# A change to a kernel

A Trainium2 kernel in Tile. Each change is traced through the code before it is run; then its result is given, and at the end why.

## The inputs

From the reference program:

~~~python
kernel_name = 'mk_decoder_preln_d4_seqx_r8_cc23e3'
~~~

The reference program's inputs, by name, type and shape:

~~~text
x: float32 [16, 100, 128]
ctx_768: float32 [16, 1444, 96]
mask_BxS_bf1: bool [16, 100]
mask_BxS2_bf1: bool [16, 1444]
L0_attn_ln_g: float32 [128]
L0_attn_ln_b: float32 [128]
L0_attn_w_qkv: float32 [384, 128]
L0_attn_b_qkv: float32 [384]
L0_attn_w_ent: float32 [1, 128]
L0_attn_b_ent: float32 [1]
L0_attn_w_out: float32 [128, 128]
L0_attn_b_out: float32 [128]
L0_xattn_Wq: float32 [128, 1024]
L0_xattn_Wk: float32 [96, 1024]
L0_xattn_Wv: float32 [96, 1024]
L0_xattn_Wo: float32 [1024, 128]
L0_xattn_bo: float32 [128]
L0_ffn_gate_w: float32 [128, 8]
L0_ffn_gate_b: float32 [8]
L0_ffn_w1: float32 [8, 128, 512]
L0_ffn_w3: float32 [8, 128, 512]
L0_ffn_w2: float32 [8, 512, 128]
L1_attn_w_attn: float32 [384, 128]
L1_attn_w_proj: float32 [128, 128]
L1_xattn_Wq: float32 [128, 128]
L1_xattn_bq: float32 [128]
L1_xattn_Wk: float32 [128, 96]
L1_xattn_bk: float32 [128]
L1_xattn_Wv: float32 [128, 96]
L1_xattn_bv: float32 [128]
L1_ffn_gate_w: float32 [16, 128]
L1_ffn_expert_bias: float32 [16]
L1_ffn_w1: float32 [16, 64, 128]
L1_ffn_b1: float32 [16, 64]
L1_ffn_w2: float32 [16, 128, 64]
L1_ffn_b2: float32 [16, 128]
L1_ffn_w3: float32 [16, 64, 128]
L1_ffn_b3: float32 [16, 64]
L1_ffn_sw1: float32 [128, 128]
L1_ffn_sb1: float32 [128]
L1_ffn_sw2: float32 [128, 128]
L1_ffn_sb2: float32 [128]
L1_ffn_sw3: float32 [128, 128]
L1_ffn_sb3: float32 [128]
L2_attn_q1_w: float32 [128, 128]
L2_attn_q2_w: float32 [128, 128]
L2_attn_k1_w: float32 [128, 128]
L2_attn_k2_w: float32 [128, 128]
L2_attn_v_w: float32 [256, 128]
L2_attn_c_w: float32 [128, 256]
L2_attn_subln_w: float32 [16]
L2_attn_lq1: float32 [8]
L2_attn_lk1: float32 [8]
L2_attn_lq2: float32 [8]
L2_attn_lk2: float32 [8]
L2_attn_bn_gamma: float32 [128]
L2_attn_bn_beta: float32 [128]
L2_xattn_wq: float32 [128, 128]
L2_xattn_bq: float32 [128]
L2_xattn_wk: float32 [96, 128]
L2_xattn_bk: float32 [128]
L2_xattn_wv: float32 [96, 128]
L2_xattn_bv: float32 [128]
L2_xattn_wo: float32 [128, 128]
L2_xattn_bo: float32 [128]
L2_ffn_router_w: float32 [8, 128]
L2_ffn_router_b: float32 [8]
L2_ffn_w1: float32 [8, 128, 512]
L2_ffn_b1: float32 [8, 512]
L2_ffn_w2: float32 [8, 512, 128]
L2_ffn_b2: float32 [8, 128]
L2_ffn_gamma: float32 [128]
L2_ffn_beta: float32 [128]
L3_attn_Wq: float32 [128, 128]
L3_attn_bq: float32 [128]
L3_attn_Wk: float32 [128, 128]
L3_attn_bk: float32 [128]
L3_attn_Wv: float32 [128, 128]
L3_attn_bv: float32 [128]
L3_attn_Wo: float32 [128, 128]
L3_attn_bo: float32 [128]
L3_xattn_Wq: float32 [128, 128]
L3_xattn_Wk: float32 [96, 128]
L3_xattn_Wv: float32 [96, 128]
L3_xattn_W_film_in: float32 [128, 256]
L3_xattn_b_film_in: float32 [256]
L3_xattn_W_film_out: float32 [128, 256]
L3_xattn_b_film_out: float32 [256]
L3_xattn_g_norm_in: float32 [128]
L3_xattn_b_norm_in: float32 [128]
L3_xattn_g_norm_out: float32 [128]
L3_xattn_b_norm_out: float32 [128]
L3_xattn_g_ffn: float32 [128]
L3_xattn_b_ffn: float32 [128]
L3_xattn_W1: float32 [128, 512]
L3_xattn_b1: float32 [512]
L3_xattn_W2: float32 [512, 128]
L3_xattn_b2: float32 [128]
L3_xattn_log_dt: float32 [128]
L3_xattn_A_re: float32 [128, 64]
L3_xattn_A_im: float32 [128, 64]
L3_xattn_C_re: float32 [128, 64]
L3_xattn_C_im: float32 [128, 64]
L3_xattn_D_skip: float32 [128]
L3_xattn_mod_gate: float32 []
L3_ffn_wg: float32 [8, 128]
L3_ffn_bg: float32 [8]
L3_ffn_Wgate: float32 [8, 512, 128]
L3_ffn_Wup: float32 [8, 512, 128]
L3_ffn_Wdown: float32 [8, 128, 512]
~~~

## The kernel

This version passes the check below. Parts that the changes do not touch are left out, as marked.

~~~python
import math
from contextlib import ExitStack
from itertools import chain
import numpy as np
import concourse.bass as bass
import concourse.tile as tile
from concourse import bass_utils, mybir
F32 = mybir.dt.float32
U8 = mybir.dt.uint8
I32 = mybir.dt.int32
BF16 = mybir.dt.bfloat16
AF = mybir.ActivationFunctionType
ALU = mybir.AluOpType
AX = mybir.AxisListType
PSUM = bass.MemoryType.PSUM
B, S, D = 16, 100, 128
NT = B * S
G4 = 4 * S
NG = B // 4
VW = 188
CK = 1444
CD = 96
CA = CD + 1
NCH = 12
CKP = NCH * 128
NTL = (2 * NT + 8 * 127) // 128
# ... lines 27 to 34 left out
    at, n = {}, 0
    for name, a in parts:
        at[name] = (n, a.shape[axis])
# ... lines 38 to 52 left out
    cn = np.zeros((B, CKP, CA), f)
# ... lines 54 to 59 left out
    rest = tm[4 * np.arange(NG)[None, :] + np.arange(128)[:, None] // 32, 68 + np.arange(128)[:, None] % 32]
# ... lines 61 to 76 left out
    cols = [
        ("l0_g", col(i["L0_attn_ln_g"])), ("l0_b", col(i["L0_attn_ln_b"])),
        ("l0_bqk", col(i["L0_attn_b_qkv"][:256])),
        ("l1_b1", np.concatenate([col(i["L1_ffn_b1"]), col(i["L1_ffn_sb1"])], axis=1)),
        ("l1_b3", np.concatenate([col(i["L1_ffn_b3"]), col(i["L1_ffn_sb3"])], axis=1)),
        ("l2_bng", col(i["L2_attn_bn_gamma"])), ("l2_bnb", col(i["L2_attn_bn_beta"])),
# ... lines 83 to 105 left out
    e8, be = np.arange(8), np.arange(128)
# ... lines 107 to 109 left out
    same = be[:, None] % 8 == be[None, :] % 8
# ... lines 111 to 190 left out
class Decoder:
    def __init__(self, tc, ctx, ins, at, out):
        self.tc, self.nc, self.ins, self.out = tc, tc.nc, ins, out
        self.rat, self.cat, self.kat, self.wat, self.xat = at
        nc = self.nc
        cp = self.cp = ctx.enter_context(tc.tile_pool(name="const", bufs=1))
        self.fw = ctx.enter_context(tc.tile_pool(name="fw", bufs=1))
        self.X = cp.tile([S, B, D], F32, name="X")
        def room(name, rows=128):
# ... lines 200 to 203 left out
        self.cst, self.colv, self.rowv, self.wts = room("cst"), room("colv"), room("rowv", S), room("wts")
# ... lines 205 to 218 left out
        self.ident = self.k("ident")
        self.kern = None
        self.XN = cp.tile([S, B, D], F32, name="XN")
        self.XT = cp.tile([128, NT], F32, name="XT")
# ... lines 223 to 230 left out
        self.a_mv = cp.tile([S, B, 2], F32, name="a_mv")
        self.a_rs = cp.tile([S, B], F32, name="a_rs")
# ... lines 233 to 236 left out
    def c(self, n, j=0, w=1):
        a, _ = self.cat[n]
        return self.colv[:, a + j : a + j + w]
    def r(self, n):
        a, w = self.rat[n]
        return self.rowv[:, a : a + w]
    def w(self, n, lo=0, width=None):
        a, w = self.wat[n]
        return self.wts[:, a + lo : a + (w if width is None else lo + width)]
# ... lines 246 to 248 left out
    def ln(self, pool, src, dst, eps):
        nc = self.nc
        st = pool.tile([S, B, 6], F32, tag="ln_st", name="ln_st")
        mv = pool.tile([S, B, 2], F32, tag="ln_mv", name="ln_mv")
        for b in range(B):
            nc.vector.bn_stats(st[:, b, :], src[:, b, :])
            nc.vector.bn_aggr(mv[:, b, :], st[:, b, :])
        sd = pool.tile([S, B], F32, tag="ln_sd", name="ln_sd")
        nc.scalar.activation(sd, mv[:, :, 1], AF.Sqrt, bias=self.eps[eps][:S])
        rs = pool.tile([S, B], F32, tag="ln_rs", name="ln_rs")
        nc.vector.reciprocal(rs, sd)
        for b in range(B):
            eng = nc.gpsimd if b % 2 else nc.vector
            eng.tensor_scalar(dst[:, b, :], src[:, b, :], mv[:, b, 0:1], rs[:, b : b + 1], ALU.subtract, ALU.mult)
    def turn(self, psp, src, dst, scale=None, bias=None):
        nc = self.nc
        for g in range(NG):
            ps = psp.tile([128, 512], F32, tag="ps", name="ps_turn")
            for j in range(4):
                nc.tensor.transpose(ps[:, j * S : (j + 1) * S], src[:, 4 * g + j, :], self.ident[:S, :S])
            o = dst[:, g * G4 : (g + 1) * G4]
            if scale is None:
                self.copy(o, ps[:, :G4])
            else:
                nc.vector.tensor_scalar(o, ps[:, :G4], scale, bias, ALU.mult, ALU.add)
    def ahead(self, g, psp, tag="ps", pin=lambda i: i):
        nc = self.nc
        self.stats4(g, self.X, pin)
        yield
        self.norm4(g, self.X, self.XN, pin)
        yield
        ps = psp.tile([128, 512], F32, tag=tag, name="ps_turn")
        for j in range(4):
            pin(nc.tensor.transpose(ps[:, j * S : (j + 1) * S], self.XN[:, 4 * g + j, :], self.ident[:S, :S]))
        pin(self.copy(self.XT[:, g * G4 : (g + 1) * G4], ps[:, :G4]))
    def stats4(self, g, src, pin=lambda i: i, bias=1e-5, scale=None):
        nc, cols = self.nc, slice(4 * g, 4 * g + 4)
        for b in range(4 * g, 4 * g + 4):
            pin(nc.vector.bn_stats(self.a_st[:, b, :], src[:, b, :]))
            pin(nc.vector.bn_aggr(self.a_mv[:, b, :], self.a_st[:, b, :]))
        v = self.a_mv[:, cols, 1]
        if scale is not None:
            pin(nc.vector.tensor_scalar(v, v, scale, None, ALU.mult))
        self.root(self.a_rs[:, cols], v, bias, ALU.add, pin)
    def norm4(self, g, src, dst, pin=lambda i: i):
        for b in range(4 * g, 4 * g + 4):
            pin(self.nc.vector.tensor_scalar(dst[:, b, :], src[:, b, :], self.a_mv[:, b, 0:1], self.a_rs[:, b : b + 1],
                                             ALU.subtract, ALU.mult))
    def root(self, out, v, c, op, pin=lambda i: i):
        shape = list(out.shape)
        pin(self.nc.gpsimd.tensor_scalar(out, v, c, None, op))
        m = self.mhalf[: shape[0]].to_broadcast(shape) if len(shape) == 2 else self.mhalf[: shape[0]].unsqueeze(2).to_broadcast(shape)
        pin(self.nc.gpsimd.tensor_tensor(out, out, m, ALU.pow))
    def at_once(self, g, psp, tag="ps"):
        for _ in self.ahead(g, psp, tag):
            pass
    def add_rows(self, dst, row):
        self.nc.gpsimd.tensor_tensor(dst, dst, row.unsqueeze(1).to_broadcast([S, B, D]), ALU.add)
    def attn(self, pools, units, halves, mode, finish, prep):
        nc, tc = self.nc, self.tc
        wp, w1, psS, psT, psO = pools
        pin = tc.keep_in_program_order
        mm = lambda *a, **k: pin(nc.tensor.matmul(*a, **k))
        turn = lambda o, i: pin(nc.tensor.transpose(o, i, self.ident[: i.shape[0], : i.shape[0]]))
        mask = self.k("tri3" if mode == "clip" else "tri")[:S].unsqueeze(1).to_broadcast([S, 4, S])
        so = self.k("so")
        N = len(units)
        kbs, scs, pts, oss, fin = {}, {}, {}, {}, {}
        later = self.later = []
        def masked(i):
            _, k, cols, _ = units[i]
# ... lines 320 to 322 left out
        def scores(i, g):
            q, _, cols, _ = units[i]
# ... lines 325 to 352 left out
            ps = psT.tile([128, 512], F32, tag="ps", name="ps_pt")
# ... lines 354 to 363 left out
                ps = psO.tile([128, 512], F32, tag="po", name="ps_pv")
# ... lines 365 to 374 left out
            ps = psO.tile([128, 512], F32, tag="po", name="ps_so")
# ... lines 376 to 384 left out
        for _ in prep(0):
# ... lines 386 to 413 left out
    def attn_layer(self, pools, qT, kT, va, mode, wo, scale, prep):
        nc = self.nc
        wp, w1, psS, psT, psO = pools
# ... lines 417 to 421 left out
            ps = psT.tile([128, 512], F32, tag="ps", name="ps_ot")
# ... lines 423 to 426 left out
            pr = psO.tile([128, 512], F32, tag="po", name="ps_out")
# ... lines 428 to 432 left out
    def project(self, psp, g, wt, dst, bias=None, scale=1.0):
        nc, cols = self.nc, slice(g * G4, (g + 1) * G4)
        ps = psp.tile([128, 512], F32, tag="ps", name="ps_proj")
# ... lines 436 to 443 left out
        ps = psp.tile([128, 512], F32, tag="po", name="ps_v")
# ... lines 445 to 449 left out
    def attn_pools(self, st):
        tc = self.tc
        wp = st.enter_context(tc.tile_pool(name="wp", bufs=2))
        w1 = st.enter_context(tc.tile_pool(name="w1", bufs=1))
        psS = st.enter_context(tc.tile_pool(name="psS", bufs=3, space=PSUM))
        psT = st.enter_context(tc.tile_pool(name="psT", bufs=2, space=PSUM))
        psO = st.enter_context(tc.tile_pool(name="psO", bufs=3, space=PSUM))
        return wp, w1, psS, psT, psO
    def l0_attn(self):
        nc = self.nc
        with ExitStack() as st:
            wp, w1, psS, psT, psO = pools = self.attn_pools(st)
# ... lines 462 to 472 left out
            def prep(g):
                bs = slice(4 * g, 4 * g + 4)
# ... lines 475 to 477 left out
                ps = psT.tile([128, 512], F32, tag="ps", name="ps_turn")
                for j in range(4):
                    nc.tensor.transpose(ps[:, j * S : (j + 1) * S], self.XN[:, 4 * g + j, :], self.ident[:S, :S])
                nc.scalar.activation(self.XT[:, g * G4 : (g + 1) * G4], ps[:, :G4], AF.Identity, bias=self.c("l0_b"),
                                     scale=self.c("l0_g"))
# ... lines 483 to 488 left out
                ps = psO.tile([128, 512], F32, tag="po", name="ps_g")
# ... lines 490 to 509 left out
        nc.vector.tensor_reduce(s, src, AX.X, ALU.add, apply_absolute_value=True)
# ... lines 511 to 513 left out
        ps = psM.tile([128, 512], F32, tag="ps", name="ps_q")
# ... lines 515 to 529 left out
    def l1_attn(self):
        with ExitStack() as st:
            wp, w1, psS, psT, psO = pools = self.attn_pools(st)
# ... lines 533 to 541 left out
    def l2_attn(self):
        nc = self.nc
        with ExitStack() as st:
            wp, w1, psS, psT, psO = pools = self.attn_pools(st)
            XT = self.XT
# ... lines 547 to 551 left out
            room = self.fw.tile([128, 12288], F32, tag="big", name="l2_qk")
# ... lines 553 to 563 left out
                    ps = psO.tile([128, 512], F32, tag="po", name="ps_v")
# ... lines 565 to 587 left out
            ys = {}
# ... lines 589 to 612 left out
            def ended(g, mm, turn):
                bs = slice(4 * g, 4 * g + 4)
# ... lines 615 to 624 left out
                        ps = psT.tile([128, 512], F32, tag="ps", name="ps_ot")
# ... lines 626 to 630 left out
                        pr = psO.tile([128, 512], F32, tag="po", name="ps_out")
# ... lines 632 to 644 left out
    def l3_attn(self):
        nc = self.nc
        with ExitStack() as st:
            wp, w1, psS, psT, psO = pools = self.attn_pools(st)
# ... lines 649 to 655 left out
            def prep(g):
                bs = slice(4 * g, 4 * g + 4)
# ... lines 658 to 674 left out
                    ps = psT.tile([128, 512], F32, tag="ps", name="ps_turn")
# ... lines 676 to 680 left out
    def xattn_weights(self, tag, nh, d, scale, xw, psA, extra=0):
        nc, at = self.nc, self.xat[tag]
        raw = self.fw.tile([128, 12288], F32, tag="big", name=f"{tag}_raw")
        n = self.ins[tag].shape[-1]
        nc.sync.dma_start(out=raw[:d, :n], in_=self.ins[tag])
        v = {}
        for key, (a, w) in at.items():
            v[key] = raw[:d, a : a + w].rearrange("p (h e) -> p h e", h=nh)
        wqk = xw.tile([128, nh, CA], F32, name=f"{tag}_wqk")
        for h0 in range(0, nh, 5):
            m = min(5, nh - h0)
            ps = psA.tile([128, 512], F32, tag="ps", name="ps_w")
            for j in range(m):
                nc.tensor.matmul(ps[:, j * CA : (j + 1) * CA], lhsT=v["q"][:, h0 + j, :], rhs=v["k"][:, h0 + j, :],
                                 start=True, stop=True)
            nc.scalar.mul(wqk[:, h0 : h0 + m, :].rearrange("p h e -> p (h e)"), ps[:, : m * CA], scale)
        cq = xw.tile([CA, nh], F32, name=f"{tag}_cq")
        if "bq" in v:
            ps = psA.tile([128, 512], F32, tag="ps", name="ps_w")
            for h in range(nh):
                nc.tensor.matmul(ps[:CA, h : h + 1], lhsT=v["k"][:, h, :], rhs=v["bq"][:, h, :], start=True, stop=True)
            nc.vector.tensor_scalar(cq, ps[:CA, :nh], scale, None, ALU.mult)
        else:
            nc.vector.memset(cq, 0.0)
        if "o" not in v:
            return wqk, cq, None
        wvo = xw.tile([CA, nh, D + extra], F32, name=f"{tag}_wvo")
        for h0 in range(0, nh, 4):
            m = min(4, nh - h0)
            ps = psA.tile([128, 512], F32, tag="ps", name="ps_w")
            for j in range(m):
                nc.tensor.matmul(ps[:CA, j * D : (j + 1) * D], lhsT=v["v"][:, h0 + j, :], rhs=v["o"][:, h0 + j, :],
                                 start=True, stop=True)
            self.copy(wvo[:, h0 : h0 + m, :D], ps[:CA, : m * D].rearrange("p (h e) -> p h e", h=m))
        return wqk, cq, wvo
    def queries(self, b, nh, wqk, cq, wp, psA, bufs=2):
# ... lines 717 to 720 left out
            ps = psA.tile([128, 512], F32, tag="ps", name="ps_qk")
# ... lines 722 to 729 left out
    def l1_xattn(self):
        nc, tc, ins = self.nc, self.tc, self.ins
        pin = tc.keep_in_program_order
        mm = lambda *a, **k: pin(nc.tensor.matmul(*a, **k))
        turn = lambda o, i: pin(nc.tensor.transpose(o, i, self.ident[: i.shape[0], : i.shape[0]]))
        with ExitStack() as st:
            xw = st.enter_context(tc.tile_pool(name="xw", bufs=1))
            wp = st.enter_context(tc.tile_pool(name="wp", bufs=2))
            cx = st.enter_context(tc.tile_pool(name="cx", bufs=3))
            psS = st.enter_context(tc.tile_pool(name="psS", bufs=2, space=PSUM))
            psA = st.enter_context(tc.tile_pool(name="psA", bufs=2, space=PSUM))
# ... lines 741 to 744 left out
                ct = cx.tile([CA, CK], F32, tag="ct", name="ct")
                nc.sync.dma_start(out=ct[:CD], in_=ins["ctxT"][b, :CD])
                nc.sync.dma_start(out=ct[CD:CA], in_=ins["ctxT"][b, CD:CA])
                cn = cx.tile([128, NCH, CA], F32, tag="cn", name="cn", bufs=5)
# ... lines 749 to 752 left out
            wqk, cq, _ = self.xattn_weights("l1x", 1, 128, 128.0 ** -0.5, xw, psA)
# ... lines 754 to 759 left out
                ps = psA.tile([128, 512], F32, tag="ps", name="ps_o")
# ... lines 761 to 799 left out
                ps = psA.tile([128, 512], F32, tag="ps", name="ps_t")
# ... lines 801 to 824 left out
    def l0_xattn(self):
        nc, tc, ins = self.nc, self.tc, self.ins
# ... lines 827 to 829 left out
        with ExitStack() as st:
            xw = st.enter_context(tc.tile_pool(name="xw", bufs=1))
            wp = st.enter_context(tc.tile_pool(name="wp", bufs=2))
            cx = st.enter_context(tc.tile_pool(name="cx", bufs=2))
            psS = st.enter_context(tc.tile_pool(name="psS", bufs=4, space=PSUM))
            psO = st.enter_context(tc.tile_pool(name="psO", bufs=2, space=PSUM))
            psA = st.enter_context(tc.tile_pool(name="psA", bufs=2, space=PSUM))
            mm = lambda *a, **k: tc.keep_in_program_order(nc.tensor.matmul(*a, **k))
            small = lambda name: psA.tile([128, 512], F32, tag="ps", name=name)
            ctx = {}
            def fetch(b):
                ct = cx.tile([CA, CK], F32, tag="ct", name="ct")
                nc.sync.dma_start(out=ct[:CD], in_=ins["ctxT"][b, :CD])
                nc.sync.dma_start(out=ct[CD:CA], in_=ins["ctxT"][b, CD:CA])
                cn = cx.tile([128, NCH, CA], F32, tag="cn", name="cn", bufs=3)
# ... lines 845 to 847 left out
            wqk, cq, wvo = self.xattn_weights("l0x", nh, 64, 0.125, xw, psA, 1)
# ... lines 849 to 919 left out
            ahead, taps = [], self.s4d_first()
# ... lines 921 to 950 left out
    def l2_xattn(self):
        nc, tc, ins = self.nc, self.tc, self.ins
# ... lines 953 to 957 left out
        NS, LEAD = 8 * NB, 4
        with ExitStack() as st:
            xw = st.enter_context(tc.tile_pool(name="xw", bufs=1))
            wp = st.enter_context(tc.tile_pool(name="wp", bufs=2))
            cx = st.enter_context(tc.tile_pool(name="cx", bufs=2))
            psS = st.enter_context(tc.tile_pool(name="psS", bufs=3, space=PSUM))
            psT = st.enter_context(tc.tile_pool(name="psT", bufs=3, space=PSUM))
            psO = st.enter_context(tc.tile_pool(name="psO", bufs=1, space=PSUM))
# ... lines 966 to 979 left out
                ct = cts[b] = cx.tile([CA, CK], F32, tag="ct", name="ct")
# ... lines 981 to 1060 left out
            def values(b, c, pt):
                n, V = keys[c][1] - keys[c][0], Vs[b]
                for k, cols in enumerate(blocks):
                    for r in range(0, 128, 32):
                        v = 128 + 9 * (r // 32) if k else r
                        mm(O[r : r + 32, cols], lhsT=V[:n, c, v : v + 32],
                                         rhs=pt[:n, r // 32, cols], start=(c == 0 and k == 0), stop=(c == NK - 1),
                                         skip_group_check=True)
            done, pts = [], {}
            def attend(b, i, pool=psT, tag="t"):
                c, half = i // 2, 1 - i % 2
# ... lines 1072 to 1155 left out
        ps = psM.tile([128, 512], F32, tag="ps", name="ps_lg")
# ... lines 1157 to 1174 left out
    def share(self, v, ne, w1, name, eps=0.0):
# ... lines 1176 to 1207 left out
    def ffn_pools(self, st):
        tc = self.tc
        w1 = st.enter_context(tc.tile_pool(name="w1", bufs=1))
        wp = st.enter_context(tc.tile_pool(name="wp", bufs=2))
        psG = st.enter_context(tc.tile_pool(name="psG", bufs=2, space=PSUM))
        psM = st.enter_context(tc.tile_pool(name="psM", bufs=2, space=PSUM))
        psO = st.enter_context(tc.tile_pool(name="psO", bufs=2, space=PSUM))
        return w1, wp, psG, psM, psO
    def big(self, name):
        t = self.fw.tile([128, 12288], F32, tag="big", name=f"{name}_sb")
# ... lines 1218 to 1227 left out
        pn = psM.tile([128, 512], F32, tag="ps", name="ps_n")
        nc.tensor.matmul(pn[:, :S], lhsT=fs, rhs=ones, start=True, stop=True)
        pr = psM.tile([128, 512], F32, tag="ps", name="ps_r")
# ... lines 1231 to 1325 left out
    def moe(self, wt, gw, bg, on_probs, follow, taps=False):
        nc, tc = self.nc, self.tc
        ENG = (mybir.EngineType.PE, mybir.EngineType.Activation, mybir.EngineType.DVE)
        with ExitStack() as st:
            w1, wp, psG, psM, psO = self.ffn_pools(st)
            dr = st.enter_context(tc.tile_pool(name="dram", bufs=1, space=bass.MemoryType.DRAM))
# ... lines 1332 to 1338 left out
            yd = dr.tile([2 * NT + 128 * NTL, D], F32, name="yd")
# ... lines 1340 to 1348 left out
            side = iter(())
            if taps:
                side = chain(self.s4d_rest(w1, wp), self.quant(w1, psM, self.w("l1_qkv"), 384, "wq"),
# ... lines 1352 to 1357 left out
            def turned(t):
                ps = psM.tile([128, 512], F32, tag="ps", name="ps_x")
                nc.tensor.transpose(ps[:, :128], xgs.pop(t), self.ident)
                xT = wp.tile([128, 128], F32, tag="xT", name="xT")
# ... lines 1362 to 1369 left out
            def up(xT, wa, wb, v):
                pg = psG.tile([128, 512], F32, tag="pg", name="pg")
                pu = psG.tile([128, 512], F32, tag="pu", name="pu")
# ... lines 1373 to 1380 left out
            def down(t, h, v, wg):
                po = psO.tile([128, 512], F32, tag="po", name="ps_o")
# ... lines 1383 to 1412 left out
            for g in range(NG):
                x = self.X[:, 4 * g : 4 * g + 4, :]
                yy = wp.tile([S, 2, 4, D], F32, tag="yy", name="yy", bufs=4)
                for k in range(2):
                    got = (nc.scalar if k else nc.sync).dma_start(out=yy[:, k], in_=yd[k * NT + g * G4 : k * NT + (g + 1) * G4].rearrange("(b t) d -> t b d", t=S))
                    for put in puts:
                        tc.add_manual_dep(got.ins, put.ins.name, mybir.DependencyInfo(mybir.DependencyClass.Sync, mybir.DependencyReason.DATA))
# ... lines 1420 to 1423 left out
    def l1_ffn(self, wt):
        nc = self.nc
        with ExitStack() as st:
            w1, wp, psG, psM, psO = self.ffn_pools(st)
            self.add_rows(self.X, self.r("l1_sb2"))
            lg = self.logits(self.w("l1_gw"), 16, None, w1, psM)
# ... lines 1430 to 1432 left out
            sel, _ = self.top2(lg, 16, w1)
# ... lines 1434 to 1436 left out
            for g in range(NG):
                ps = psM.tile([128, 512], F32, tag="ps", name="ps_gt")
                for j in range(4):
                    nc.tensor.transpose(ps[:16, j * S : (j + 1) * S], cmb[:, 4 * g + j, :], self.ident[:S, :S])
                self.copy(gT[:, g * G4 : (g + 1) * G4], ps[:16, :G4])
            dr = st.enter_context(self.tc.tile_pool(name="dram", bufs=1, space=bass.MemoryType.DRAM))
# ... lines 1443 to 1452 left out
            def down(g, h):
                acc = psO.tile([128, 512], F32, tag="po", name="ps_o")
                for c in CHUNKS:
                    nc.tensor.matmul(acc[:, :G4], lhsT=wc[:, c, :], rhs=h[:, c, :], start=c == CHUNKS[0], stop=False)
                nc.tensor.matmul(acc[:, :G4], lhsT=self.l1_b2, rhs=gT[:, g * G4 : (g + 1) * G4], start=False, stop=True)
                y = wp.tile([128, G4], F32, tag="y", name="y")
                nc.scalar.copy(y, acc[:, :G4])
                ps = psM.tile([128, 512], F32, tag="ps", name="ps_y")
                for j in range(4):
                    nc.tensor.transpose(ps[:S, j * D : (j + 1) * D], y[:, j * S : (j + 1) * S], self.ident)
                x = self.X[:, 4 * g : 4 * g + 4, :]
                nc.vector.tensor_tensor(x, ps[:S].rearrange("p (b d) -> p b d", b=4), x, ALU.add)
                self.at_once(g, psM)
                nc.vector.bn_stats(self.bst[:, g, :], self.XT[:, g * G4 : (g + 1) * G4])
            CHUNKS, pend, shr = (8, 0, 1, 2, 3, 4, 5, 6, 7), None, {0: shares(0)}
            for g in range(NG):
                cols = slice(g * G4, (g + 1) * G4)
                if g + 1 < NG:
                    shr[g + 1] = shares(g + 1)
                h = wp.tile([128, 9, G4], F32, tag="h", name="h")
                for c in CHUNKS:
                    pg = psG.tile([128, 512], F32, tag="pg", name="pg")
                    pu = psG.tile([128, 512], F32, tag="pu", name="pu")
                    nc.tensor.matmul(pg[:, :G4], lhsT=wa[:, c * 128 : (c + 1) * 128], rhs=self.XT[:, cols],
                                     start=True, stop=True)
                    nc.tensor.matmul(pu[:, :G4], lhsT=wb[:, c * 128 : (c + 1) * 128], rhs=self.XT[:, cols],
                                     start=True, stop=True)
                    sl = wp.tile([128, G4], F32, tag="sl", name="sl")
                    nc.scalar.activation(sl, pg[:, :G4], AF.Silu, bias=self.c("l1_b1", c))
                    nc.vector.scalar_tensor_tensor(h[:, c, :], pu[:, :G4], self.c("l1_b3", c), sl, ALU.add, ALU.mult)
                    if c < 8:
                        nc.gpsimd.tensor_tensor(h[:, c, :], h[:, c, :], shr[g][:, c, :], ALU.mult)
                    if c == 1 and pend is not None:
# ... lines 1486 to 1488 left out
    def l2_ffn(self):
        nc = self.nc
        with ExitStack() as st:
            w1, wp, psG, psM, psO = self.ffn_pools(st)
            self.add_rows(self.XN, self.r("l2_b2"))
            self.add_rows(self.X, self.r("l2_beta"))
            z = w1.tile([S, B, D], F32, name="z")
            for g in range(NG):
                h = wp.tile([128, 4, G4], F32, tag="h", name="h")
                for c in range(4):
                    pg = psG.tile([128, 512], F32, tag="pg", name="pg")
                    nc.tensor.matmul(pg[:, :G4], lhsT=self.w("l2_w1", c * 128, 128),
                                     rhs=self.XT[:, g * G4 : (g + 1) * G4], start=True, stop=True)
                    nc.scalar.activation(h[:, c, :], pg[:, :G4], AF.Relu, bias=self.c("l2_b1", c))
                po = psO.tile([128, 4, 128], F32, tag="po", name="ps_o")
                for j in range(4):
                    for c in range(4):
                        nc.tensor.matmul(po[:S, j, :], lhsT=h[:, c, j * S : (j + 1) * S],
                                         rhs=self.w("l2_w2", c * 128, 128), start=(c == 0), stop=(c == 3))
                v, x, z4 = (t[:, 4 * g : 4 * g + 4, :] for t in (self.XN, self.X, z))
                nc.vector.tensor_tensor(v, po[:S], v, ALU.add)
                self.stats4(g, self.XN)
                self.norm4(g, self.XN, z)
                nc.vector.tensor_tensor(z4, z4, self.r("l2_gamma").unsqueeze(1).to_broadcast([S, 4, D]), ALU.mult)
                nc.vector.tensor_tensor(x, x, z4, ALU.add)
                self.at_once(g, psM)
    def add_affine(self, z, g, b, psM):
        nc = self.nc
        self.add_rows(self.X, self.r(b))
        for j in range(NG):
            v = z[:, 4 * j : 4 * j + 4, :]
            nc.vector.tensor_tensor(v, v, self.r(g).unsqueeze(1).to_broadcast([S, 4, D]), ALU.mult)
            x = self.X[:, 4 * j : 4 * j + 4, :]
            nc.vector.tensor_tensor(x, x, v, ALU.add)
            self.at_once(j, psM)
    def s4d_first(self):
        nc, p = self.nc, self.cp
        V, NS = nc.vector, 64
        room = p.tile([128, 9, NS], F32, name="taps")
        place = dict(a=0, th=1, ea=2, lim=3, tn=4, e1=5, e2=6, near=7, em1=8, kk=0, sn=3, cs=4, ab=5, sth=6, cm1=7, cth=0,
                     zr=3, zi=4, z1=5, den=0, ia=1)
        t = lambda n: room[:, place[n], :]
# ... lines 1531 to 1543 left out
        nc.scalar.activation(tn, lim, AF.Tanh, scale=0.5)
# ... lines 1545 to 1554 left out
        V.tensor_scalar(kk, th, 1.0 / (2.0 * math.pi), m, ALU.mult, ALU.add)
        V.tensor_scalar(kk, kk, -m, None, ALU.add)
        c1 = 6.28125
        c2 = float(np.float32(2.0 * math.pi - c1))
        c3 = 2.0 * math.pi - c1 - c2
        for cc in (c1, c2, c3):
            V.scalar_tensor_tensor(th, kk, -cc, th, ALU.mult, ALU.add)
        V.tensor_scalar(th, th, math.pi, -math.pi, ALU.min, ALU.max)
        half = p.tile([128, 1], F32, name="half")
        V.memset(half, math.pi / 2.0)
# ... lines 1565 to 1567 left out
        nc.scalar.activation(sn, th, AF.Sin, scale=0.5)
        nc.scalar.activation(cs, ab, AF.Sin, scale=-0.5, bias=half)
# ... lines 1570 to 1580 left out
        den, ia, inv = t("den"), t("ia"), room[:, 6:8, :].unsqueeze(1)
# ... lines 1582 to 1587 left out
        self.taps = zr, zi, z1, inv
        yield
    def s4d_rest(self, p, pw):
        nc, V, NS = self.nc, self.nc.vector, 64
        cre, cim = self.c("C_re", 0, NS), self.c("C_im", 0, NS)
        zr, zi, z1, inv = self.taps
        kern = self.kern = self.cp.tile([128, S], F32, name="kern")
# ... lines 1595 to 1601 left out
        def cmul(o, x, y, n):
# ... lines 1603 to 1609 left out
            V.tensor_tensor(o[0], u[0], u[1], ALU.subtract)
# ... lines 1611 to 1618 left out
        yield from cmul(at(nm, 0, 1), (one(cre), one(cim)), (one(z1), one(zi)), 1)
        yield from cmul(at(gt, 0, 1), at(nm, 0, 1), at(inv, 0, 1), 1)
        pwr = p.tile([128, 6, 2, NS], F32, name="pwr")
        sq = lambda o, x: cmul(at(pwr, o, 1), x, x, 1)
        yield from sq(0, at(bt, 1, 1))
        yield from cmul(at(bt, 2, 2), at(bt, 0, 2), all_of(at(pwr, 0, 1), 2), 2)
        yield from sq(1, at(pwr, 0, 1))
        yield from cmul(at(bt, 4, 4), at(bt, 0, 4), all_of(at(pwr, 1, 1), 4), 4)
        yield from sq(2, at(pwr, 1, 1))
        yield from cmul(at(bt, 8, 2), at(bt, 0, 2), all_of(at(pwr, 2, 1), 2), 2)
        yield from cmul(at(pwr, 3, 1), at(bt, 9, 1), at(bt, 1, 1), 1)
        yield from cmul(at(gt, 1, 1), at(gt, 0, 1), at(pwr, 3, 1), 1)
        yield from sq(4, at(pwr, 3, 1))
        yield from cmul(at(gt, 2, 2), at(gt, 0, 2), all_of(at(pwr, 4, 1), 2), 2)
        yield from sq(5, at(pwr, 4, 1))
        yield from cmul(at(gt, 4, 4), at(gt, 0, 4), all_of(at(pwr, 5, 1), 4), 4)
        yield from sq(0, at(pwr, 5, 1))
        yield from cmul(at(gt, 8, 2), at(gt, 0, 2), all_of(at(pwr, 0, 1), 2), 2)
        V.tensor_scalar(gt[:, :, 0, :], gt[:, :, 0, :], 2.0, None, ALU.mult)
        V.tensor_scalar(gt[:, :, 1, :], gt[:, :, 1, :], -2.0, None, ALU.mult)
        yield
        for i in range(10):
            for j in (0, 5):
                pr = pw.tile([128, 5, 2 * NS], F32, tag="pr", name="pr")
                g = gt[:, i].rearrange("p r n -> p (r n)").unsqueeze(1).to_broadcast([128, 5, 2 * NS])
# ... lines 1644 to 1650 stand in the diff
            xw = st.enter_context(tc.tile_pool(name="xw", bufs=1))
            wp = st.enter_context(tc.tile_pool(name="wp", bufs=2))
            cx = st.enter_context(tc.tile_pool(name="cx", bufs=2))
            psS = st.enter_context(tc.tile_pool(name="psS", bufs=1, space=PSUM))
            psT = st.enter_context(tc.tile_pool(name="psT", bufs=1, space=PSUM))
            psA = st.enter_context(tc.tile_pool(name="psA", bufs=2, space=PSUM))
            wqk, cq, _ = self.xattn_weights("l3x", 4, 32, 1.0 / math.sqrt(32.0), xw, psA)
            nc.vector.memset(cq[CD:CA, :], 1.0)
            NU = 3
            t8 = xw.tile([128, NU * B + NG], U8, name="tmr8")
            nc.sync.dma_start(out=t8, in_=ins["tmr"])
            tmr = xw.tile([128, NU * B + NG], F32, name="tmr")
# ... lines 1663 to 1673 stand in the diff
                cnt = xw.tile([128, NUN], F32, name="cnt")
            def fetch(b):
                ct = cx.tile([CA, CK], F32, tag="ct", name="ct", bufs=5)
                nc.sync.dma_start(out=ct[:CD], in_=ins["ctxT"][b, :CD])
                vm = cx.tile([CA, CK], U8, tag="vm", name="vm", bufs=1)
                nc.sync.dma_start(out=vm[CD:CA], in_=ins["vmask"][b : b + 1])
                nc.gpsimd.tensor_scalar(ct[CD:CA], vm[CD:CA], -1.0, BIG, ALU.add, ALU.mult)
                ctx[b] = ct
            def keys(b):
                cn = cx.tile([128, NCH, CA], F32, tag="cn", name="cn", bufs=1)
                nc.sync.dma_start(out=cn, in_=ins["ctxn"][b])
                return cn
            def scores(g, b, u):
                ps = psS.tile([128, CKP], F32, tag="s", name="ps_s")
                rest = [(j, 4 * g + j) for j in range(4)] if b is None else [(None, b)]
                for n0 in range(0, CK, 512):
                    n1 = min(n0 + 512, CK)
                    for j, bb in rest:
                        q = qks[bb].rearrange("p h q -> p (h q)")
                        if j is None:
                            o, q = ps[:, n0:n1], q[:, 128 * u : 128 * u + 128]
                        else:
                            o, q = ps[32 * j : 32 * j + 32, n0:n1], q[:, 4 * S - 32 :]
                        nc.tensor.matmul(o, lhsT=q, rhs=ctx[bb][:, n0:n1], start=True, stop=True)
# ... lines 1698 to 1702 left out
            def candidates(s, ex, i):
# ... lines 1704 to 1706 left out
                m8 = big[:, i]
                for k, (n0, n1) in enumerate(SEG):
                    pin(nc.vector.max(cd[:, k, :], s[:, n0:n1]))
                yield wk, m8, nm
                fl = cd.rearrange("p a b -> p (a b)")
                for j in range(4):
                    pin(nc.vector.max(m8[:, j, :], fl))
                    if j == 0:
                        nc.scalar.mul(nm, m8[:, 0, 0:1], -1.0)
                        nc.scalar.activation(ex[:, :CK], s, AF.Exp, bias=nm)
                    if j < 3:
                        pin(nc.vector.match_replace(fl, m8[:, j, :], fl, MARK))
                pin(nc.vector.tensor_scalar(wk, s, m8[:, 3, 7:8], None, ALU.is_ge))
                yield wk, m8, nm
            def kept_exponents(ex, wk, m8, nm, i):
                e8 = wp.tile([128, 32], F32, tag="e8", name="e8")
                sm = wp.tile([128, 1], F32, tag="sm", name="sm")
                nc.scalar.activation(e8, m8.rearrange("p a b -> p (a b)"), AF.Exp, bias=nm, accum_out=sm)
                nc.gpsimd.tensor_tensor(ex[:, :CK], ex[:, :CK], wk, ALU.mult)
                nc.scalar.activation(wk, wk, AF.Identity, accum_out=cnt[:, i : i + 1])
                return sm
            def largest(s, ex):
# ... lines 1729 to 1732 left out
                for j in range(4):
                    pin(nc.vector.max(m8[:, j, :], cur))
                    if j == 0:
                        nc.scalar.mul(nm, m8[:, 0, 0:1], -1.0)
                        nc.scalar.activation(ex[:, :CK], s, AF.Exp, bias=nm)
# ... lines 1738 to 1740 left out
            def exponents(ex, wk, m8, nm):
                e8 = wp.tile([128, 32], F32, tag="e8", name="e8")
                sm = wp.tile([128, 1], F32, tag="sm", name="sm")
                nc.scalar.activation(e8, m8.rearrange("p a b -> p (a b)"), AF.Exp, bias=nm, accum_out=sm)
                nc.scalar.activation(wk, wk, AF.Exp, bias=nm)
                nc.gpsimd.tensor_tensor(ex[:, :CK], ex[:, :CK], wk, ALU.subtract)
# ... lines 1747 to 1755 left out
            def gather(b, ex, rw, r0, r1, first, last):
                if first:
                    acc[b] = psT.tile([128, 3, 512], F32, tag="m", name="ps_m")
                for c in range(NCH):
                    nc.tensor.matmul(acc[b][:, c // 4, (c % 4) * S : (c % 4 + 1) * S], lhsT=ex[r0:r1, c * 128 : (c + 1) * 128],
                                     rhs=rw[r0:r1], start=first and c % 4 == 0, stop=last, skip_group_check=True)
            def mean(b, cn):
                pt = wp.tile([128, NCH, S], F32, tag="pt", name="pt", bufs=1)
                nc.scalar.copy(pt.rearrange("p (g c) q -> p g (c q)", g=3), acc.pop(b)[:, :, : 4 * S])
                pc = psA.tile([128, 512], F32, tag="ps", name="ps_c")
                for c in range(NCH):
                    nc.tensor.matmul(pc[:CD, :S], lhsT=cn[:, c, :CD], rhs=pt[:, c, :],
                                     start=(c == 0), stop=(c == NCH - 1))
                cc = wp.tile([CD, S], F32, tag="cc", name="cc")
                nc.scalar.copy(cc, pc[:CD, :S])
                pd = psA.tile([128, 512], F32, tag="ps", name="ps_ct")
                nc.tensor.matmul(pd[:, :S], lhsT=self.l3x_v, rhs=cc, start=True, stop=True)
                nc.scalar.copy(CT[:, b * S : (b + 1) * S], pd[:, :S])
            units = []
            for g in range(NG):
                units.append((g, None, NU))
# ... lines 1777 to 1780 left out
            def begin(i):
                g, b, u = units[i]
                if b is None:
                    for bb in range(4 * g, 4 * g + 4):
                        qks[bb] = self.queries(bb, 4, wqk, cq, wp, psA, 5)
                return scores(g, b, u)
            def gathered(i, ex, sm, m8):
                g, b, u = units[i]
                tm = tmr[:, NU * B + g : NU * B + g + 1] if b is None else tmr[:, NU * b + u : NU * b + u + 1]
                rw = weights(sm, m8, tm, u)
                yield
                if b is None:
                    left[g] = ex, rw
                    return
                gather(b, ex, rw, 0, 128, u == 0, False)
                if u == NU - 1:
                    j = b % 4
                    gather(b, *left[b // 4], 32 * j, 32 * j + 32, False, True)
                    mean(b, cns.pop(b))
            N, rest = len(units), iter(())
            s = kept(begin(0))
            for i, (g, b, u) in enumerate(units):
                ex = EX[2 + g % 2] if b is None else EX[nx % 2]
                if b is not None:
                    nx += 1
                    if u == 1:
                        cns[b] = keys(b)
                    if u == NU - 1 and b + 4 < B:
                        fetch(b + 4)
                for j, (wk, m8, nm) in enumerate(candidates(s, ex, i) if fast else largest(s, ex)):
                    if j == 0:
                        next(rest, None)
                        if i + 1 < N:
                            ps = begin(i + 1)
                        next(rest, None)
                        if i + 1 < N:
# ... lines 1817 to 1823 stand in the diff
                nc.vector.tensor_scalar(sure, big[:, :, 3, 7], -0.5 * BIG, None, ALU.is_gt)
                nc.vector.scalar_tensor_tensor(sure, cnt, 32.0, sure, ALU.not_equal, ALU.mult)
                bad = xw.tile([128, 1], F32, name="bad")
                nc.vector.tensor_reduce(bad, sure, AX.X, ALU.max)
                po = psA.tile([128, 512], F32, tag="ps", name="ps_odd")
                one = xw.tile([128, 1], F32, name="one")
                nc.gpsimd.memset(one, 1.0)
                nc.tensor.matmul(po[:1, :1], lhsT=bad, rhs=one, start=True, stop=True)
                nc.vector.tensor_copy(odd, po[:1, :1])
    def l3_xattn(self):
        nc, tc, ins = self.nc, self.tc, self.ins
        with ExitStack() as outer:
            lp = outer.enter_context(tc.tile_pool(name="lp", bufs=1))
# ... lines 1837 to 1907 stand in the diff
        if 1 in layers:
            self.l0_xattn()
        if 2 in layers:
            self.moe(self.big("l0f"), self.w("l0_gw"), self.r("l0_bg"), True, True, taps=True)
        if 3 in layers:
            self.l1_attn()
        if 4 in layers:
            self.l1_xattn()
        if 5 in layers:
            self.l1_ffn(self.big("l1f"))
        if 6 in layers:
            self.l2_attn()
        if 7 in layers:
            self.l2_xattn()
        if 8 in layers:
            self.l2_ffn()
        if 9 in layers:
            self.l3_attn()
        if 10 in layers:
            self.l3_xattn()
        if 11 in layers:
            self.moe(self.big("l3f"), self.w("l3_gw"), self.r("l3_bg"), False, False)
        for g in range(NG):
            b = slice(4 * g, 4 * g + 4)
            self.nc.sync.dma_start(out=self.out[:, b, :], in_=self.X[:, b, :])
def build(arrays, at, layers=range(12)):
    import concourse.bacc as bacc
    nc = bacc.Bacc("TRN2", target_bir_lowering=False, num_devices=1)
    ins = {
# ... lines 1937 to 1939 left out
    out = nc.dram_tensor("out_x", (S, B, D), F32, kind="ExternalOutput").ap()
    with tile.TileContext(nc) as tc, ExitStack() as ctx:
        Decoder(tc, ctx, ins, at, out).run(layers)
# ... lines 1943 to 1948 left out
~~~

## The check

Each version is built for the chip and then run in the instruction-level simulator with its race detector on. The run must end, and the outputs must be finite and agree with the reference within bounds. A version can fail by a data race, a semaphore race, a deadlock, NaN or inf, wrong values, a read of memory that it has not written, or a refusal by the build. The simulator fills memory that was never written with NaN and refuses most reads of bytes that still belong to an earlier tile. Tile gives a tile its slot at its first write; tiles of one tag take their slots in the order in which the code first writes them, while other ready work may be reordered; a deadlock over slots is found when the kernel is built.

## Change 1, to the kernel above

~~~diff
--- before.py
+++ after.py
@@ -1644,7 +1644,7 @@
                 V.tensor_tensor(pr, bt[:, j : j + 5].rearrange("p j r n -> p j (r n)"), g, ALU.mult)
                 V.tensor_reduce(kern[:, 10 * i + j : 10 * i + j + 5], pr, AX.X, ALU.add)
                 yield
-    def l3_means(self, CT, odd):
+    def l3_means(self, CT, odd, room, aside=None):
         nc, tc, ins = self.nc, self.tc, self.ins
         fast = odd is not None
         with ExitStack() as st:
@@ -1663,11 +1663,11 @@
             nc.vector.tensor_copy(tmr, t8)
             nc.vector.tensor_scalar(tmr, tmr, 0.25, None, ALU.mult)
             sel = self.k("tok").rearrange("p (u q) -> p u q", u=NU + 1)
-            room = self.fw.tile([128, 12288], F32, tag="big", name="l3x_ex")
             EX = [room[:, CKP * j : CKP * (j + 1)] for j in range(4)]
             for t in EX:
                 nc.gpsimd.memset(t[:, CK:], 0.0)
             ctx, qks, acc, pin = {}, {}, {}, tc.keep_in_program_order
+            side = aside(xw, psA) if aside else iter(())
             NUN = NG + NU * B
             if fast:
                 big = xw.tile([128, NUN, 4, 8], F32, name="big")
@@ -1817,7 +1817,9 @@
                             s = kept(ps)
                 sm = kept_exponents(ex, wk, m8, nm, i) if fast else exponents(ex, wk, m8, nm)
                 rest = gathered(i, ex, sm, m8)
-            for _ in rest:
+                if i > 2:
+                    next(side, None)
+            for _ in chain(rest, side):
                 pass
             if fast:
                 sure = xw.tile([128, NUN], F32, name="sure")
@@ -1837,71 +1839,143 @@
             CT = lp.tile([128, NT], F32, name="CT")
             kern = self.kern
             odd = lp.tile([1, 1], I32, name="odd")
-            self.l3_means(CT, odd)
+            x1 = lp.tile([128, B, S], F32, name="x1")
+            ed = lp.tile([S, B], F32, name="ed")
+            nc.vector.tensor_scalar(ed, self.a_mv[:, :, 1], 1.0 + 1e-5, None, ALU.mult)
+            self.root(ed, ed, 1e-10, ALU.add)
+            mg = lp.tile([128, 1], F32, name="mg")
+            a, _ = self.rat["mg"]
+            nc.sync.dma_start(out=mg, in_=ins["rowv"][:, a : a + 1].to_broadcast([128, 1]))
+            fsb = {}
+            for bname in ("fi", "fo"):
+                t = fsb[bname] = lp.tile([128, 2], F32, name=f"{bname}_sb")
+                nc.vector.tensor_scalar(t, self.c(bname, 0, 2), mg, None, ALU.mult)
+                nc.vector.tensor_scalar(t[:, 0:1], t[:, 0:1], 1.0, None, ALU.add)
+            nc.vector.tensor_tensor(kern[:, 0:1], kern[:, 0:1], self.c("D"), ALU.add)
+            self.add_rows(self.X, self.r("l3x_bo"))
+            room = self.fw.tile([128, 12288], F32, tag="big", name="l3x_ex")
+            TP = 38
+            taps = room[:, 4 * CKP : 4 * CKP + 128 * TP].rearrange("p (l m) -> p l m", m=128)
+            def aside(dp, psp):
+                for g in range(NG):
+                    x0 = dp.tile([S, 4, D], F32, tag="x0", name="x0")
+                    for j in range(4):
+                        b = 4 * g + j
+                        nc.gpsimd.tensor_scalar(x0[:, j, :], self.XN[:, b, :], self.a_mv[:, b, 0:1], ed[:, b : b + 1],
+                                                ALU.subtract, ALU.mult)
+                        yield
+                    ps = psp.tile([128, 512], F32, tag="ps", name="ps_turn")
+                    for j in range(4):
+                        nc.tensor.transpose(ps[:, j * S : (j + 1) * S], x0[:, j, :], self.ident[:S, :S])
+                    nc.scalar.activation(x1[:, 4 * g : 4 * g + 4, :].rearrange("p b t -> p (b t)"), ps[:, :G4],
+                                         AF.Identity, bias=self.c("b_in"), scale=self.c("g_in"))
+                    yield
+                for l in range(TP):
+                    nc.scalar.activation(taps[:, l, :], self.ident, AF.Identity, scale=kern[:, l : l + 1])
+                    if l % 2:
+                        yield
+            self.l3_means(CT, odd, room, aside)
             v = nc.values_load(odd[0:1, 0:1], min_val=0, max_val=128, skip_runtime_bounds_check_because="a count of 128 rows")
             with tc.If(v > 0):
-                self.l3_means(CT, None)
+                self.l3_means(CT, None, room)
             with ExitStack() as st:
                 w1, wp, psG, psM, psO = self.ffn_pools(st)
-                fl = lambda a: a.rearrange("p b t -> p (b t)")
+                xt = self.XN
                 x0 = w1.tile([S, B, D], F32, name="x0")
-                self.ln(w1, self.XN, x0, 1e-5)
-                x1 = w1.tile([128, B, S], F32, name="x1")
-                self.turn(psM, x0, fl(x1), self.c("g_in"), self.c("b_in"))
-                mg = w1.tile([128, 1], F32, name="mg")
-                a, _ = self.rat["mg"]
-                nc.sync.dma_start(out=mg, in_=ins["rowv"][:, a : a + 1].to_broadcast([128, 1]))
-                def film(wname, bname, v):
-                    sb = w1.tile([128, 2], F32, name=f"{bname}_sb")
-                    nc.vector.tensor_scalar(sb, self.c(bname, 0, 2), mg, None, ALU.mult)
-                    nc.vector.tensor_scalar(sb[:, 0:1], sb[:, 0:1], 1.0, None, ALU.add)
-                    for g in range(NG):
-                        cols = slice(g * G4, (g + 1) * G4)
-                        m = []
-                        for j, tg in enumerate(("pg", "pu")):
-                            ps = psG.tile([128, 512], F32, tag=tg, name="ps_f")
-                            nc.tensor.matmul(ps[:, :G4], lhsT=self.w(wname, 128 * j, 128), rhs=CT[:, cols],
-                                             start=True, stop=True)
-                            s = wp.tile([128, G4], F32, tag=f"fm{j}", name="fm")
-                            nc.scalar.activation(s, ps[:, :G4], AF.Identity, scale=mg, bias=sb[:, j : j + 1])
-                            m.append(s)
-                        nc.gpsimd.tensor_tensor(v[:, cols], v[:, cols], m[0], ALU.mult)
-                        nc.gpsimd.tensor_tensor(v[:, cols], v[:, cols], m[1], ALU.add)
-                film("l3x_fi", "fi", fl(x1))
-                k0 = w1.tile([128, 1], F32, name="k0")
-                nc.vector.tensor_tensor(k0, kern[:, 0:1], self.c("D"), ALU.add)
-                y = w1.tile([128, B, S], F32, name="y")
-                nc.vector.tensor_scalar(y, x1, k0, None, ALU.mult)
-                for l in range(1, S):
-                    nc.vector.scalar_tensor_tensor(y[:, :, l:], x1[:, :, : S - l], kern[:, l : l + 1], y[:, :, l:],
-                                                   ALU.mult, ALU.add)
-                film("l3x_fo", "fo", fl(y))
-                xt = self.XN
-                for g in range(NG):
-                    ps = psM.tile([128, 512], F32, tag="ps", name="ps_y")
+                yd = w1.tile([128, B, S], F32, name="yd")
+                nc.gpsimd.memset(yd[:, :, :TP], 0.0)
+                def film(g, wname, bname, v):
+                    m = []
+                    for j, tg in enumerate(("pg", "pu")):
+                        ps = psG.tile([128, 512], F32, tag=tg, name="ps_f")
+                        nc.tensor.matmul(ps[:, :G4], lhsT=self.w(wname, 128 * j, 128), rhs=CT[:, g * G4 : (g + 1) * G4],
+                                         start=True, stop=True)
+                        t = wp.tile([128, G4], F32, tag=f"fm{j}", name="fm")
+                        nc.scalar.activation(t, ps[:, :G4], AF.Identity, scale=mg, bias=fsb[bname][:, j : j + 1])
+                        m.append(t)
+                    nc.gpsimd.tensor_tensor(v, v, m[0], ALU.mult)
+                    nc.gpsimd.tensor_tensor(v, v, m[1], ALU.add)
+                def last_taps(half):
+                    bs = slice(8 * half, 8 * half + 8)
+                    for l in range(TP, S):
+                        o, i = yd[:, bs, l:], x1[:, bs, : S - l]
+                        if l == TP:
+                            nc.vector.tensor_scalar(o, i, kern[:, l : l + 1], None, ALU.mult)
+                        else:
+                            nc.vector.scalar_tensor_tensor(o, i, kern[:, l : l + 1], o, ALU.mult, ALU.add)
+                        if l % 4 == 3:
+                            yield
+                def first_taps(g):
+                    v = x1[:, 4 * g : 4 * g + 4, :]
+                    acc = psO.tile([128, 512], F32, tag="po", name="ps_y")
+                    o = acc[:, :G4].rearrange("p (b t) -> p b t", b=4)
+                    for l in range(TP):
+                        nc.tensor.matmul(o[:, :, l:], lhsT=taps[:, l, :], rhs=v[:, :, : S - l], start=l == 0, stop=l == TP - 1,
+                                         skip_group_check=True)
+                        if l % 5 == 4:
+                            yield
+                    y = ys[g] = wp.tile([128, G4], F32, tag="y4", name="y4")
+                    nc.vector.tensor_tensor(y, acc[:, :G4], yd[:, 4 * g : 4 * g + 4, :].rearrange("p b t -> p (b t)"), ALU.add)
+                    yield
+                def following(g):
+                    y, bs = ys.pop(g), slice(4 * g, 4 * g + 4)
+                    v = xt[:, bs, :]
+                    film(g, "l3x_fo", "fo", y)
+                    yield
+                    ps = psM.tile([128, 512], F32, tag="ps", name="ps_yt")
                     for j in range(4):
-                        nc.tensor.transpose(ps[:S, j * D : (j + 1) * D], y[:, 4 * g + j, :], self.ident)
-                    v = xt[:, 4 * g : 4 * g + 4, :]
+                        nc.tensor.transpose(ps[:S, j * D : (j + 1) * D], y[:, j * S : (j + 1) * S], self.ident)
                     nc.vector.tensor_tensor(v, ps[:S].rearrange("p (b d) -> p b d", b=4), v, ALU.add)
-                self.ln(w1, xt, x0, 1e-5)
-                self.turn(psM, x0, self.XT, self.c("g_ffn"), self.c("b_ffn"))
-                self.add_rows(xt, self.r("l3x_b2"))
-                for g in range(NG):
+                    self.stats4(g, xt)
+                    yield
+                    self.norm4(g, xt, x0)
+                    nc.gpsimd.tensor_tensor(v, v, self.r("l3x_b2").unsqueeze(1).to_broadcast([S, 4, D]), ALU.add)
+                    yield
+                    ps = psM.tile([128, 512], F32, tag="ps", name="ps_turn")
+                    for j in range(4):
+                        nc.tensor.transpose(ps[:, j * S : (j + 1) * S], x0[:, 4 * g + j, :], self.ident[:S, :S])
+                    xT = self.XT[:, g * G4 : (g + 1) * G4]
+                    nc.scalar.activation(xT, ps[:, :G4], AF.Identity, bias=self.c("b_ffn"), scale=self.c("g_ffn"))
+                    yield
                     h = wp.tile([128, 4, G4], F32, tag="h", name="h")
                     for c in range(4):
                         pg = psG.tile([128, 512], F32, tag="pg", name="pg")
-                        nc.tensor.matmul(pg[:, :G4], lhsT=self.w("l3x_w1", c * 128, 128),
-                                         rhs=self.XT[:, g * G4 : (g + 1) * G4], start=True, stop=True)
+                        nc.tensor.matmul(pg[:, :G4], lhsT=self.w("l3x_w1", c * 128, 128), rhs=xT, start=True, stop=True)
                         nc.scalar.activation(h[:, c, :], pg[:, :G4], AF.Gelu, bias=self.c("l3x_b1", c))
+                    yield
                     po = psO.tile([128, 4, 128], F32, tag="po", name="ps_o")
                     for j in range(4):
                         for c in range(4):
                             nc.tensor.matmul(po[:S, j, :], lhsT=h[:, c, j * S : (j + 1) * S],
                                              rhs=self.w("l3x_w2", c * 128, 128), start=(c == 0), stop=(c == 3))
-                    v = xt[:, 4 * g : 4 * g + 4, :]
                     nc.vector.tensor_tensor(v, po[:S], v, ALU.add)
-                self.ln(w1, xt, x0, 1e-5)
-                self.add_affine(x0, "l3x_go", "l3x_bo", psM)
+                    self.stats4(g, xt)
+                    yield
+                    self.norm4(g, xt, x0)
+                    z = x0[:, bs, :]
+                    nc.gpsimd.tensor_tensor(z, z, self.r("l3x_go").unsqueeze(1).to_broadcast([S, 4, D]), ALU.mult)
+                    yield
+                    x = self.X[:, bs, :]
+                    nc.vector.tensor_tensor(x, x, z, ALU.add)
+                    yield from self.ahead(g, psM)
+                    yield
+                ys = {}
+                for g in range(NG):
+                    film(g, "l3x_fi", "fi", x1[:, 4 * g : 4 * g + 4, :].rearrange("p b t -> p (b t)"))
+                    if g == 1:
+                        for _ in last_taps(0):
+                            pass
+                rest, behind = last_taps(1), []
+                for g in range(NG):
+                    for _ in first_taps(g):
+                        next(rest, None)
+                        for p in behind:
+                            next(p, None)
+                    for _ in rest if g == 1 else ():
+                        pass
+                    behind.append(following(g))
+                while behind:
+                    behind = [p for p in behind if next(p, 0) is None]
     def run(self, layers):
         if 0 in layers:
             self.l0_attn()
~~~

### Trace

1. The hunks in order.
- Hunk 1: `l3_means` takes `room` and `aside`.
- Hunk 2: the `room` tile (tag "big", pool `fw`) leaves `l3_means`; `side` is built on `xw` and `psA`.
- Hunk 3: `next(side, None)` for units `i > 2`, then a final drain.
- Hunk 4, outer part: new `lp` tiles `x1`, `ed`, `mg`, `fi_sb`, `fo_sb`; `kern[:, 0:1]` gets D in place; `l3x_bo` is added to `X` early; `taps` is a slice of `room`; `aside` adds tag "x0" in `xw` and "ps" tiles in `psA`.
- Hunk 4, inner part: the convolution splits into lags 0..37 on TensorE (psO "po") and 38..99 on VectorE (`yd`); the tail becomes `following(g)`, interleaved; new tag "y4" in `wp`.

2. Does `taps` fit in `room`? `4 * CKP` is 6144 and `128 * TP` is 4864, so it ends at 11008, under 12288, and starts after `EX[3]`. All 38 slices are written before the fast call ends, by `chain(rest, side)`. The `If` body writes only the `EX` ranges and gets an empty `side`.

3. Does "big" (bufs=1) cycle? `room` is now declared before `xattn_weights` declares `l3x_raw`, but slots go by first write. The first write of raw is `dma_start(out=raw[:d, :n]`, coded before the first write of `room`, `memset(t[:, CK:], 0.0)`. In the fast call raw comes first, its readers finish, and `room` takes the slot. That call is sound.

4. The second call. `self.l3_means(CT, None, room)` inside `tc.If(v > 0)` runs the unchanged line `self.xattn_weights("l3x", 4, 32, ...)`, which does `raw = self.fw.tile([128, 12288], F32, tag="big", ...)` again. The sequence on the single slot:
- raw (call 1) is written, read and released.
- `room` is written in call 1 and holds the slot.
- raw (call 2) needs the slot for its DMA inside the `If`.
- `room` is still accessed later: the memsets and `ex` writes inside the `If`, and `lhsT=taps[:, l, :]` in `first_taps` after it.

Before the change each call made its own `room`, released at that call's end. Now the release of `room` needs its last accessors. Those inside the `If` depend on `wqk`, through `queries` and `scores`, and `wqk` depends on raw (call 2). Raw (call 2) needs the release of `room`. The pool line reads `tc.tile_pool(name="fw", bufs=1)` and neither `tile()` call overrides bufs. A second slot would not be granted. The `If` body is traced and scheduled whatever `v` is at run time, so the cycle is present at build: a deadlock over slots.

5. Is `ed` right? It computes (var·(1+1e-5) + 1e-10)^(-1/2) from `a_mv[:, :, 1]`, and `aside` subtracts `a_mv[:, b, 0:1]` from `XN`. The old code normalised `XN` afresh with `self.ln(w1, self.XN, x0, 1e-5)`. If `a_mv` held the statistics of `X` from `ahead`, with `XN` = (X − mean)·rs, a second norm would scale `XN` by (var/(var+ε) + ε)^(-1/2), which equals (X − mean)·(var(1+ε) + ε²)^(-1/2). That matches `ed` only when the operand is `X`, while the printed line reads `self.XN[:, b, :]`. `X` also has `l3x_bo` added by then. The lines of `l3_attn` that last write `a_mv` and `XN` are left out, so a value fault here is suspected and not established.

6. Operand legality in `aside`. GpSimd `tensor_scalar` touches SBUF only. The transposes write `ps[:, j*S:(j+1)*S]`, 400 columns of one bank, and ScalarE evacuates them. Tag "x0" has one slot; trip g=1 writes after the four transposes of g=0, all coded earlier. The "ps" tile is written and read within one step of the generator, so it crosses no yield.

7. Count of side steps: 4 × 5 = 20 yields, then 19 for the taps, 39 in all. Units 3..51 give 49 calls, so `side` finishes inside the loop.

8. The matmul group in `first_taps`. Lag 0 has `start=True` and writes all 400 columns. The Trainium skill, "PSUM — Partial Sum Buffer", states that such a matmul clears the written-bits of the bank and sets those of its columns, and that later matmuls without it add where the bit is set. Lag 1 adds on columns 1..99 of each batch, lag 37 on 37..99. `yd[:, :, :38]` is zeroed, lag 38 writes `yd[:, bs, 38:]` from `x1[:, bs, :62]`, lag 99 adds one column. The split covers every lag once.

9. Is `yd` complete before it is read? Half 0 is drained at `g == 1` of the film loop, after films 0 and 1. Half 1 is created after all films and drained by `for _ in rest if g == 1`, before `first_taps(2)`. Groups 2 and 3 read finished data.

10. Slots in the interleave. `first_taps` yields 8 times (l = 4, 9, ..., 34, then once more); `following` yields at steps 1 to 7 in its own body, then twice in `ahead`, then once.
- During `first_taps(1)`, acc(1) holds one "po" slot; `following(0)` takes the other at its sixth step, writes and reads it in that step.
- During `first_taps(2)` and (3) the same holds, with the older generator only in `ahead`.
- "y4" has two slots: y(1) is written at the eighth step, y(0) was last read at step 2.

No cycle arises here. `ys.pop(g)` runs after `ys[g]` is set.

11. Shared statistics. `stats4(g, ...)` writes only columns 4g..4g+3 of `a_mv` and `a_rs`, after `aside` and `ed` have read them in program order. The early `l3x_bo` add is equivalent provided nothing in between reads `X`; the printed lines of `l3_means` show no such read. The in-place `kern[:, 0:1]` add precedes `taps[:, 0, :]`.

12. Space. `x1` (6400 bytes), `ed` and "x0" (2048 bytes) now live during `l3_means`, about 8.5 KiB more per partition. The total cannot be formed from the printed lines, so a refusal for space stays possible.

13. Weighing. The cycle of step 4 is certain on every schedule and is met at build, before any value is computed: `room` must stay live across the `If`, while the `If` body asks for another "big" tile in a one-slot pool. The space question of step 12 is only possible, and the suspected value fault of step 5 would show only after a run. The forecast is a deadlock over the "big" slot, found when the kernel is built.

Verdict before the run: it deadlocks (chance of passing: 4 in 100).

### Result

The version deadlocked.

~~~text
DeadlockException: Deadlock detected!
Tile l3x_raw_33071 (needed by I-33072, InstDMACopy from kernel.py::685) is waiting for a slot of tag 'big' of pool 'fw' (bufs=1); all of that tag's slots are held by l3x_ex_28317.
Tile cn_33375 (needed by I-33376, InstDMACopy from kernel.py::1684) is waiting for a slot of tag 'cn' (without tag= or offset=, a tile's tag is its name) of pool 'cx' (bufs=1); all of that tag's slots are held by cn_33209.
Tile ct_33420 (needed by I-33421, InstDMACopy from kernel.py::1677) is waiting for a slot of tag 'ct' (without tag= or offset=, a tile's tag is its name) of pool 'cx' (bufs=5); all of that tag's slots are held by ct_33092, ct_33097, ct_33102, ct_33107, ct_33254.
Tile vm_33588 (needed by I-33589, InstDMACopy from kernel.py::1679) is waiting for a slot of tag 'vm' (without tag= or offset=, a tile's tag is its name) of pool 'cx' (bufs=1); all of that tag's slots are held by vm_33422.
If the tiles on a line above must be live at the same time, raise bufs= for their tag or give some of them another tag.
  line 2020, in kernel: nc = build(arrays, at)
  line 2015, in build: with tile.TileContext(nc) as tc, ExitStack() as ctx:
~~~

## Trying a fix

Step 4 found it: `l3x_raw_33071` is the second call's `raw`, `l3x_ex_28317` is `room`, at bufs=1; the `cn`, `ct`, `vm` lines likely follow. `raw` can borrow `room`'s EX columns. Step 5's suspect is mended too: `aside` gets statistics of `XN`, its operand.

~~~diff
--- before.py
+++ after.py
@@ -679,7 +679,8 @@
                     self.copy(qkT[j][:, g * G4 : (g + 1) * G4], ps[:, :G4])
             self.attn_layer(pools, qkT[0], qkT[1], vs, "clip", self.w("l3_out"), 0.5, prep)
-    def xattn_weights(self, tag, nh, d, scale, xw, psA, extra=0):
+    def xattn_weights(self, tag, nh, d, scale, xw, psA, extra=0, raw=None):
         nc, at = self.nc, self.xat[tag]
-        raw = self.fw.tile([128, 12288], F32, tag="big", name=f"{tag}_raw")
+        if raw is None:
+            raw = self.fw.tile([128, 12288], F32, tag="big", name=f"{tag}_raw")
         n = self.ins[tag].shape[-1]
         nc.sync.dma_start(out=raw[:d, :n], in_=self.ins[tag])
@@ -1655,5 +1656,5 @@
             psT = st.enter_context(tc.tile_pool(name="psT", bufs=1, space=PSUM))
             psA = st.enter_context(tc.tile_pool(name="psA", bufs=2, space=PSUM))
-            wqk, cq, _ = self.xattn_weights("l3x", 4, 32, 1.0 / math.sqrt(32.0), xw, psA)
+            wqk, cq, _ = self.xattn_weights("l3x", 4, 32, 1.0 / math.sqrt(32.0), xw, psA, raw=room)
             nc.vector.memset(cq[CD:CA, :], 1.0)
             NU = 3
@@ -1841,7 +1842,6 @@
             odd = lp.tile([1, 1], I32, name="odd")
             x1 = lp.tile([128, B, S], F32, name="x1")
-            ed = lp.tile([S, B], F32, name="ed")
-            nc.vector.tensor_scalar(ed, self.a_mv[:, :, 1], 1.0 + 1e-5, None, ALU.mult)
-            self.root(ed, ed, 1e-10, ALU.add)
+            for g in range(NG):
+                self.stats4(g, self.XN)
             mg = lp.tile([128, 1], F32, name="mg")
             a, _ = self.rat["mg"]
@@ -1862,5 +1862,5 @@
                     for j in range(4):
                         b = 4 * g + j
-                        nc.gpsimd.tensor_scalar(x0[:, j, :], self.XN[:, b, :], self.a_mv[:, b, 0:1], ed[:, b : b + 1],
+                        nc.gpsimd.tensor_scalar(x0[:, j, :], self.XN[:, b, :], self.a_mv[:, b, 0:1], self.a_rs[:, b : b + 1],
                                                 ALU.subtract, ALU.mult)
                         yield
~~~

Neither call asks for a second "big" tile, so the cycle is gone. `raw` is read into `wqk` before the EX memsets and exponents overwrite it; its width, likely about 900 columns, stays below `taps` at 6144. `stats4` reproduces the old norm of `XN` with 1e-5. The risks are a left-out reader of the old `a_mv` or `a_rs`, and a further fault after the `If` that the deadlock hid. Chance of passing: 76 in 100.

The patched version passed the check.

The pass confirms the cure: the kernel builds with one "big" tile for both calls, and its outputs agree; it was not run on a chip. Whether the `If` body ran is not shown. The patch gives up one printed part of the change: `ed`, which used the statistics already in `a_mv`. Four `stats4` calls on `XN` replace it. The 900 columns are a guess. At that width the first memset, which starts at column 1444, does not reach `raw`, and only the exponents overwrite it. A `raw` wider than 6144 would overwrite `taps` in the second call. That no left-out line needs the old `a_mv` or `a_rs` rests on the agreeing outputs alone. The statistics hunk, never run alone, is not proven necessary.

## Why change 1 failed

The rule comes from the code and the message: a tile keeps its slot until its last access, and `fw` has `bufs=1`, so two "big" tiles cannot be live together.

Before the change these lines were safe because each call made its own `room` after raw and last used it in that call, so the slot alternated between the two.

On a chip. The build stops while the instructions are being ordered, so no program exists and nothing reaches a chip.

The trace in hindsight. Step 4 decided it, naming the slot, the holder and the waiter. Step 5 rested on left-out lines. Its algebra holds under its premise: if `a_mv` holds the statistics of `X`, the old `ed` fits the operand `X`, while `aside` reads `XN`. The patched version takes fresh statistics of `XN`, as the old `ln` did, whatever `a_mv` held before; whether the old form gives wrong values was not run. The tiles that step 12 names come to 8512 bytes, about 8.3 KiB and not 8.5. Step 12 left space open; the patched version keeps `x1` in `lp` and the "x0" tag in `xw` and builds, which settles it for all but the 64 bytes of `ed`. Steps 7 to 10 concern lines that stand in the patched version, and its pass supports them in the simulator.

To carry over. When a tile is hoisted out of a function so that it lives across several calls, list every other tile of its tag that those calls create, an `If` body included, and count the live ones against `bufs`.
